# A change to a kernel

A Trainium2 kernel in Tile for eight cores. Each change is traced through the code before it is run; then its result is given, and at the end why.

## The inputs

From the reference program:

~~~python
kernel_name = 'mk_decoder_preln_d1_seqx_r8_c6dde1'
~~~

The reference program's inputs, by name, type and shape, before any split over the cores:

~~~text
x: bfloat16 [32, 64, 256]
ctx_1024: bfloat16 [32, 64, 128]
fside_BxSx2_0: bfloat16 [32, 64, 2]
L0_attn_Wq: bfloat16 [256, 2048]
L0_attn_bq: bfloat16 [2048]
L0_attn_Wk: bfloat16 [256, 128]
L0_attn_bk: bfloat16 [128]
L0_attn_Wv: bfloat16 [256, 128]
L0_attn_bv: bfloat16 [128]
L0_attn_Wo: bfloat16 [2048, 256]
L0_attn_bo: bfloat16 [256]
L0_xattn_Wq: bfloat16 [256, 256]
L0_xattn_Wkv: bfloat16 [128, 512]
L0_xattn_Wout: bfloat16 [256, 256]
L0_xattn_bout: bfloat16 [256]
L0_ffn_gate_w: bfloat16 [16, 256]
L0_ffn_expert_up_w: bfloat16 [16, 352, 256]
L0_ffn_expert_down_w: bfloat16 [16, 256, 176]
L0_ffn_shared_up_w: bfloat16 [704, 256]
L0_ffn_shared_down_w: bfloat16 [256, 352]
~~~

## The kernel

This version passes the check below.

~~~python
DBG=[]
import math
import ml_dtypes
import numpy as np
import concourse.bass as bass
from concourse.libnrt import PhysicalAddress, get_dma_mask_from_physical, logical_to_physical_core_id
from concourse import mybir
BF = mybir.dt.bfloat16
F32 = mybir.dt.float32
ACT = mybir.ActivationFunctionType
ALU = mybir.AluOpType
AX = mybir.AxisListType
ALL = ("core_a", "core_b", "hbm")
GROUP = [list(range(8))]
MAGIC = 12582912.0
def input_shard_spec():
    return {
        "x": (ALL, None, None),
        "ctx_1024": (ALL, None, None),
        "fside_BxSx2_0": (ALL, None, None),
        "L0_ffn_expert_up_w": (ALL, None, None),
        "L0_ffn_expert_down_w": (ALL, None, None),
    }
def _consts():
    ident = np.eye(128, dtype=np.float32)
    neg = np.zeros((4, 32, 2, 2, 2, 64), np.float32)
    for g in range(4):
        for hf in range(2):
            for j in range(2):
                for i in range(2):
                    neg[g, hf * 16 + g * 4 + 2 * j + i, hf, j, i, :] = -1.0
    neg = neg.reshape(128, 512)
    sel = np.zeros((32, 4, 384), np.float32)
    for i in range(4):
        src = [2 * i] * 176 + [2 * i + 1] * 176 + [8] * 32
        for j, e in enumerate(src):
            sel[e, i, j] = 1.0
    sel = np.tile(sel.reshape(32, 1536), (2, 1))
    bf = np.concatenate([ident, neg], axis=1).astype(ml_dtypes.bfloat16)
    sel = sel.astype(ml_dtypes.bfloat16)
    f = np.zeros((128, 36), np.float32)
    for p in range(128):
        f[p, (p % 32) // 8] = 1.0
    k = 4
    for fn in range(2):
        for ax in range(2):
            for half in range(2):
                for pr in range(2):
                    sgn = -1.0 if (fn == 0 and pr == 0) else 1.0
                    f[:, k] = sgn * (10000.0 ** (-half / 2.0)) / (2 * math.pi)
                    f[:, k + 16] = 0.25 if fn == 1 else 0.0
                    k += 1
    return bf, f, sel
def kernel(tc, ins, outs):
    nc = tc.nc
    out = outs[0]
    cb, cf, cs_ = _consts()
    cb_d = nc.inline_tensor(cb, name="k_const_bf")
    cs_d = nc.inline_tensor(cs_, name="k_const_sel")
    cf_d = nc.inline_tensor(cf, name="k_const_f32")
    MS = {mybir.EngineType.PE, mybir.EngineType.DVE, mybir.EngineType.Activation, mybir.EngineType.Pool}
    with (
        tc.sbuf_pool(name="sb", bufs=1) as sb,
        tc.sbuf_pool(name="wk", bufs=5) as wk,
        tc.psum_pool(name="psa", bufs=2) as psa,
        tc.psum_pool(name="psb", bufs=2) as psb,
        tc.psum_pool(name="psf", bufs=3) as psf,
        tc.psum_pool(name="psc", bufs=1) as psc,
        tc.manual_schedule(engines=MS),
    ):
        nps = [0]
        P = "ab"
        I32 = mybir.dt.int32
        isq8 = 1.0 / math.sqrt(8.0)
        def bank(pool, dtype=F32):
            nps[0] += 1
            p = {"a": psa, "b": psb, "f": psf}[pool]
            tt = p.tile([128, 512 if dtype == F32 else 1024], dtype, tag=pool, name=f"{pool}{nps[0]}")
            DBG.append(tt)
            return tt
        def S(shape, dtype, name):
            return sb.tile(shape, dtype, name=name)
        xt = S([128, 2, 256], BF, "xt")
        pos = S([128, 2, 2], BF, "pos")
        cfs = S([128, 36], F32, "cfs")
        cst = S([128, 640], BF, "cst")
        sel = S([64, 4, 384], BF, "sel")
        zt = S([128, 256], BF, "zt")
        nc.vector.memset(zt[:], 0.0)
        wkv = S([128, 2, 256], BF, "wkv")
        bcol = S([128, 2], BF, "bcol")
        bvbc = S([64, 128], BF, "bvbc")
        bobc = S([128, 256], BF, "bobc")
        boutbc = S([128, 256], BF, "boutbc")
        ctxn = S([128, 2, 128], BF, "ctxn")
        wkv2 = S([128, 512], BF, "wkv2")
        unat = S([88, 8, 256], BF, "unat")
        dnat = S([128, 2, 384], BF, "dnat")
        snat = S([32, 2, 256], BF, "snat")
        cnat = S([96, 2, 256], BF, "cnat")
        cdnat = S([128, 2, 96], BF, "cdnat")
        wo = S([128, 16, 256], BF, "wo")
        wq2 = S([128, 2, 256], BF, "wq2")
        wout = S([128, 2, 256], BF, "wout")
        gnat = S([16, 256], BF, "gnat")
        def rowbc(name, n):
            return ins[name][:].rearrange("(o n) -> o n", o=1).to_broadcast([n, ins[name].shape[0]])
        xin = ins["x"][:].flatten_outer_dims().rearrange("(t p) h -> p t h", p=128)
        shu = ins["L0_ffn_shared_up_w"][:].rearrange("(g r) h -> r g h", g=2)
        shd = ins["L0_ffn_shared_down_w"][:].rearrange("(a p) i -> p a i", p=128)
        woin = ins["L0_attn_Wo"][:].rearrange("(h p) n -> p h n", p=128)
        nc.sync.dma_start(out=xt[:], in_=xin)
        nc.scalar.dma_start(out=pos[:], in_=ins["fside_BxSx2_0"][:].flatten_outer_dims().rearrange("(t p) c -> p t c", p=128))
        nc.sync.dma_start(out=cst[:, 0:128], in_=cb_d[:, 0:128])
        nc.scalar.dma_start(out=cfs[:], in_=cf_d[:])
        nc.sync.dma_start(out=wkv[:, :, 128:256], in_=ins["L0_attn_Wv"][:].rearrange("(c p) d -> p c d", p=128))
        nc.scalar.dma_start(out=wkv[:, :, 0:128], in_=ins["L0_attn_Wk"][:].rearrange("(c p) d -> p c d", p=128))
        nc.gpsimd.dma_start(out=bcol[:, 0:1], in_=ins["L0_attn_bk"][:].rearrange("(p o) -> p o", o=1))
        nc.gpsimd.dma_start(out=bcol[:, 1:2], in_=ins["L0_attn_bv"][:].rearrange("(p o) -> p o", o=1))
        for k in range(4):
            if k == 2:
                nc.sync.dma_start(out=bvbc[:], in_=rowbc("L0_attn_bv", 64))
            if k == 3:
                nc.sync.dma_start(out=bobc[:], in_=rowbc("L0_attn_bo", 128))
            nc.sync.dma_start(out=wo[:, k * 4 : (k + 1) * 4, :], in_=woin[:, k * 4 : (k + 1) * 4, :])
        nc.sync.dma_start(out=ctxn[:], in_=ins["ctx_1024"][:].flatten_outer_dims().rearrange("(t p) c -> p t c", p=128))
        nc.sync.dma_start(out=wkv2[:], in_=ins["L0_xattn_Wkv"][:])
        nc.sync.dma_start(out=wq2[:], in_=ins["L0_xattn_Wq"][:].rearrange("(c p) n -> p c n", p=128))
        nc.sync.dma_start(out=unat[:], in_=ins["L0_ffn_expert_up_w"][:].rearrange("e (q p) h -> p (e q) h", p=88))
        pid = nc.sync.partition_id()
        nc.sync.dma_start(out=snat[:], in_=shu[bass.ds(pid * 32, 32), :, :])
        nc.sync.dma_start(out=dnat[:, :, 352:384], in_=shd[:, :, bass.ds(pid * 32, 32)])
        for a in range(2):
            nc.sync.dma_start(
                out=dnat[:, a, 0:352].rearrange("p (e i) -> p e i", e=2),
                in_=ins["L0_ffn_expert_down_w"][:, a * 128 : (a + 1) * 128, :].rearrange("e p i -> p e i"),
            )
        nc.sync.dma_start(out=cst[:, 128:640], in_=cb_d[:, 128:640])
        nc.sync.dma_start(out=boutbc[:], in_=rowbc("L0_xattn_bout", 128))
        nc.sync.dma_start(out=wout[:], in_=ins["L0_xattn_Wout"][:].rearrange("(c p) n -> p c n", p=128))
        nc.sync.dma_start(out=cnat[:], in_=shu[256:352, :, :])
        nc.sync.dma_start(out=cdnat[:], in_=shd[:, :, 256:352])
        nc.sync.dma_start(out=gnat[:], in_=ins["L0_ffn_gate_w"][:])
        nc.sync.dma_start(out=sel[:], in_=cs_d[:].rearrange("p (r n) -> p r n", r=4))
        ident = cst[:, 0:128]
        neg = cst[:, 128:640].rearrange("p (f j n) -> p f j n", f=2, j=2)
        vbd = [S([128, 2, 16, 18], BF, f"vbd{t}") for t in range(2)]
        cwTs = [S([64, 128], BF, f"cwT{t}") for t in range(2)]
        grp = [S([128, 8], F32, f"grp{t}") for t in range(2)]
        cw = [S([128, 2, 32], BF, f"cw{t}") for t in range(2)]
        mxs = [[S([128, 2, 4, 4], BF, f"mx{t}{h}") for h in range(2)] for t in range(2)]
        xb = S([128, 2, 256], F32, "xb")
        lnc = S([128, 2], F32, "lnc")
        nc.gpsimd.memset(lnc[:, 0:1], 1e-5)
        nc.gpsimd.memset(lnc[:, 1:2], -0.5)
        def pool_prep():
            for t in range(2):
                nc.gpsimd.memset(vbd[t][:], 0.0)
                nc.gpsimd.memset(vbd[t][0:64, :, :, 8:9], 1.0)
                nc.gpsimd.memset(vbd[t][64:128, :, :, 17:18], 1.0)
                nc.gpsimd.memset(grp[t][:], -3e38)
                for h in range(2):
                    nc.gpsimd.memset(mxs[t][h][:], 0.0)
                nc.gpsimd.memset(cw[t][:], 0.0)
                nc.gpsimd.memset(cw[t][:, :, 8:9], 1.0)
        def pool_xb():
            for t in range(2):
                nc.gpsimd.tensor_add(xb[:, t, :], xt[:, t, :], bobc[:])
        raw = S([128, 2, 16], F32, "raw")
        trn = S([128, 2, 16], F32, "trn")
        tab = S([128, 2, 2, 16, 8], BF, "tab")
        warm = S([1, 1], F32, "warm")
        bcf = S([128, 2], F32, "bcf")
        def rope_table():
            nc.vector.tensor_mul(
                raw[:].rearrange("p t (f a b) -> p t f a b", f=2, a=2),
                pos[:].unsqueeze(2).unsqueeze(4).to_broadcast([128, 2, 2, 2, 4]),
                cfs[:, 4:20].rearrange("p (f a b) -> p f a b", f=2, a=2).unsqueeze(1).to_broadcast([128, 2, 2, 2, 4]),
            )
            yield
            nc.vector.tensor_add(raw[:], raw[:], cfs[:, 20:36].unsqueeze(1).to_broadcast([128, 2, 16]))
            yield
            nc.vector.tensor_scalar(trn[:], raw[:], MAGIC, MAGIC, ALU.add, ALU.subtract)
            yield
            nc.vector.tensor_sub(raw[:], raw[:], trn[:])
            nc.scalar.activation(
                tab[:].rearrange("p t f h c -> p (t f) h c"),
                raw[:].rearrange("p t (f c) -> p (t f) c", f=2).unsqueeze(2).to_broadcast([128, 4, 16, 8]),
                ACT.Sin, scale=6.2831850,
            )
            nc.scalar.activation(warm[:], tab[0:1, 0, 0, 0, 0:1], ACT.Exp)
            yield
        def layernorm(x_ap, name, xn, pool=False):
            st = S([128, 6], F32, name + "_st")
            mv = S([128, 2], F32, name + "_mv")
            rs = S([128, 1], F32, name + "_rs")
            nc.vector.bn_stats(st[:], x_ap)
            yield
            nc.vector.bn_aggr(mv[:], st[:])
            yield
            if pool:
                ve = S([128, 1], F32, name + "_v")
                nc.gpsimd.tensor_add(ve[:], mv[:, 1:2], lnc[:, 0:1])
                nc.gpsimd.tensor_tensor(rs[:], ve[:], lnc[:, 1:2], ALU.pow)
                yield
            else:
                vv = S([128, 1], F32, name + "_v")
                y0 = S([128, 1], F32, name + "_y")
                hh = S([128, 1], F32, name + "_h")
                qq = S([128, 1], F32, name + "_q")
                nc.vector.tensor_scalar(vv[:], mv[:, 1:2], 1e-5, 64.0 / 9.0, ALU.add, ALU.mult)
                yield
                nc.vector.tensor_scalar(y0[:].bitcast(I32), vv[:].bitcast(I32), -0.5, 1597463007.0, ALU.mult, ALU.add)
                yield
                nc.vector.scalar_tensor_tensor(hh[:], y0[:], vv[:], y0[:], ALU.mult, ALU.mult)
                yield
                nc.vector.scalar_tensor_tensor(qq[:], hh[:], 10.0 / 3.0, hh[:], ALU.subtract, ALU.mult)
                yield
                nc.vector.scalar_tensor_tensor(rs[:], qq[:], 5.0, y0[:], ALU.add, ALU.mult)
                yield
            nc.vector.tensor_scalar(xn[:], x_ap, mv[:, 0:1], rs[:], ALU.subtract, ALU.mult)
            yield
        def to_T(xn, dst, pool, act=False):
            pb = bank(pool, BF)
            for c in range(2):
                nc.tensor.transpose(pb[:, c * 128 : (c + 1) * 128], xn[:, c * 128 : (c + 1) * 128], ident)
            yield
            (nc.scalar.copy if act else nc.vector.tensor_copy)(dst[:], pb[:, 0:256].rearrange("p (c n) -> p c n", c=2))
            yield
        def rope(eng, pa, pbk, t, dst, name):
            t1 = S([128, 2, 128], BF, name + "_t1")
            t2 = S([128, 2, 128], BF, name + "_t2")
            eng.tensor_mul(t1[:], pa, csT[:, t, 1, :].unsqueeze(1).to_broadcast([128, 2, 128]))
            yield
            eng.tensor_mul(t2[:], pbk, csT[:, t, 0, :].unsqueeze(1).to_broadcast([128, 2, 128]))
            yield
            eng.tensor_add(dst, t1[:], t2[:])
            yield
        wos = S([128, 256], BF, "wos")
        pw = [None]
        def wo_mm(k):
            if k == 0:
                pw[0] = bank("f")
            for h in range(4 * k, 4 * k + 4):
                nc.tensor.matmul(pw[0][:, 0:256], ident, wo[:, h, :], start=(h == 0), stop=(h == 15))
            if k == 3:
                nc.scalar.copy(wos[:], pw[0][:, 0:256])
        wloc = S([128, 3, 768], BF, "wloc")
        wall = [S([128, 8, 768], BF, f"wall{j}") for j in range(3)]
        def weight_prep():
            for hf in range(2):
                pb = bank("f", BF)
                for e in range(2):
                    for q in range(4):
                        gu, k = q // 2, q % 2
                        o = gu * 384 + e * 176 + k * 88
                        nc.tensor.transpose(pb[:, o : o + 88], unat[:, e * 4 + q, hf * 128 : (hf + 1) * 128], ident[0:88, 0:88])
                for gu in range(2):
                    o = gu * 384 + 352
                    nc.tensor.transpose(pb[:, o : o + 32], snat[:, gu, hf * 128 : (hf + 1) * 128], ident[0:32, 0:32])
                nc.scalar.copy(
                    wloc[:, :, hf * 256 : (hf + 1) * 256].rearrange("p j (g n) -> p g j n", g=2),
                    pb[:, 0:768].rearrange("p (g j n) -> p g j n", g=2, j=3),
                )
                yield
            pb = bank("f", BF)
            for t in range(3):
                for a in range(2):
                    o = t * 256 + a * 128
                    nc.tensor.transpose(pb[:, o : o + 128], dnat[:, a, t * 128 : (t + 1) * 128], ident)
            nc.scalar.copy(wloc[:, :, 512:768], pb[:, 0:768].rearrange("p (j n) -> p j n", j=3))
            yield
            with tc.collective(replica_groups=GROUP, shared_outs=[w[:] for w in wall], sems=3) as cc:
                incs = []
                for j in range(3):
                    incs.append(cc.remote_dma_broadcast_einops(wall[j][:], wloc[:, j, :], remote_sem=cc.sems[j], repeat="R p f -> S p R f"))
                for j in range(3):
                    cc.wait_inc(cc.sems[j], incs[j], acquire=[wall[j][:]])
            yield
        cup = S([128, 384], BF, "cup")
        cdn = S([96, 256], BF, "cdn")
        gateT = S([128, 2, 16], BF, "gateT")
        def common_prep():
            pb = bank("a", BF)
            for hf in range(2):
                for gu in range(2):
                    o = (hf * 2 + gu) * 96
                    nc.tensor.transpose(pb[:, o : o + 96], cnat[:, gu, hf * 128 : (hf + 1) * 128], ident[0:96, 0:96])
            for a in range(2):
                nc.tensor.transpose(pb[0:96, 384 + a * 128 : 384 + (a + 1) * 128], cdnat[:, a, :], ident)
            for c in range(2):
                nc.tensor.transpose(pb[:, 640 + c * 16 : 640 + (c + 1) * 16], gnat[:, c * 128 : (c + 1) * 128], ident[0:16, 0:16])
            nc.scalar.copy(cup[:], pb[:, 0:384])
            nc.scalar.copy(cdn[:], pb[0:96, 384:640])
            nc.scalar.copy(gateT[:], pb[:, 640:672].rearrange("p (c n) -> p c n", c=2))
        def swapped(w, dst):
            wv = w.rearrange("p c (n two) -> p c n two", two=2)
            dv = dst.rearrange("p c (n two) -> p c n two", two=2)
            for i in range(2):
                nc.gpsimd.tensor_copy(dv[:, :, :, i], wv[:, :, :, 1 - i])
        csT = S([128, 2, 2, 128], BF, "csT")
        kbd = [S([128, 2, 2, 4, 64], BF, f"kbd{t}") for t in range(2)]
        wk2s = S([128, 1, 256], BF, "wk2s")
        wvs = S([128, 2, 16, 8], BF, "wvs")
        ctxT = S([128, 256], BF, "ctxT")
        wq2s = S([128, 2, 256], BF, "wq2s")
        def ctx_pre_cs():
            pb = bank("f", BF)
            for t in range(2):
                for fn in range(2):
                    o = (t * 2 + fn) * 128
                    nc.tensor.transpose(pb[:, o : o + 128], tab[:, t, fn].rearrange("p a b -> p (a b)"), ident)
            nc.scalar.copy(csT[:].rearrange("p t f n -> p (t f n)"), pb[:, 0:512])
        def ctx_vw():
            nc.gpsimd.tensor_copy(wvs[:], wkv2[:, 256:512].rearrange("p (n i d) -> p i n d", i=2, d=8))
        def ctx_swaps():
            swapped(wkv2[:, 0:256].unsqueeze(1), wk2s[:])
            swapped(wq2[:], wq2s[:])
        def ctx_pre():
            pb = bank("f", BF)
            for t in range(2):
                nc.tensor.transpose(pb[:, t * 128 : (t + 1) * 128], ctxn[:, t, :], ident)
            nc.scalar.copy(ctxT[:], pb[:, 0:256])
        def ctx_side(t):
            sl = slice(t * 128, (t + 1) * 128)
            pk = bank("f")
            for hf in range(2):
                nc.tensor.matmul(pk[:, hf * 128 : (hf + 1) * 128], wkv2[:, hf * 128 : (hf + 1) * 128], ctxT[:, sl], start=True, stop=True)
            for hf in range(2):
                nc.tensor.matmul(pk[:, 256 + hf * 128 : 256 + (hf + 1) * 128], wk2s[:, 0, hf * 128 : (hf + 1) * 128], ctxT[:, sl], start=True, stop=True)
            pks = S([128, 512], BF, f"pks{t}")
            nc.scalar.copy(pks[:], pk[:])
            yield
            kr = S([128, 2, 128], BF, f"kr{t}")
            pk4 = pks[:].rearrange("p (s f n) -> p s f n", s=2, f=2)
            yield from rope(nc.gpsimd, pk4[:, 0], pk4[:, 1], t, kr[:], f"rk{t}")
            for i in range(4):
                dst, src = kbd[t][:, :, :, i, :], kr[:].rearrange("p f (b n) -> p f b n", b=2)
                if i < 2 and t == 1:
                    nc.gpsimd.tensor_scalar(dst, src, cfs[:, i : i + 1], None, ALU.mult)
                elif i < 2:
                    nc.vector.tensor_scalar(dst, src, cfs[:, i : i + 1], None, ALU.mult)
                else:
                    nc.scalar.activation(dst, src, ACT.Copy, scale=cfs[:, i : i + 1])
            yield
        def ctx_v():
            pv2 = bank("f")
            for b in range(4):
                for i in range(2):
                    nc.tensor.matmul(pv2[i * 64 : (i + 1) * 64, b * 128 : (b + 1) * 128], ctxT[:, b * 64 : (b + 1) * 64], wvs[:, i].rearrange("p n d -> p (n d)"), start=True, stop=True)
            def copies(t):
                for i in range(2):
                    nc.scalar.copy(vbd[t][i * 64 : (i + 1) * 64, :, :, i * 9 : i * 9 + 8], pv2[i * 64 : (i + 1) * 64, t * 256 : (t + 1) * 256].rearrange("p (b n d) -> p b n d", b=2, d=8))
            return copies
        x1 = S([128, 2, 256], F32, "x1")
        x1b = S([128, 2, 256], F32, "x1b")
        x2 = S([128, 2, 256], F32, "x2")
        xn3T = [S([128, 2, 128], BF, f"xn3T{t}") for t in range(2)]
        def front(t):
            xn = S([128, 256], BF, f"xn1{t}")
            xnT = S([128, 2, 128], BF, f"xnT{t}")
            yield from layernorm(xt[:, t, :], f"ln1{t}", xn)
            yield from to_T(xn, xnT, P[t])
            pkv = bank(P[t])
            for s in (1, 0):
                for c in range(2):
                    nc.tensor.matmul(pkv[:, s * 128 : (s + 1) * 128], wkv[:, c, s * 128 : (s + 1) * 128], xnT[:, c, :], start=(c == 0), stop=(c == 1))
            yield
            kT = S([128, 128], BF, f"kT{t}")
            vT = S([128, 128], BF, f"vT{t}")
            nc.vector.tensor_scalar(vT[:], pkv[:, 128:256], bcf[:, 1:2], 1.0 / 128.0, ALU.add, ALU.mult)
            nc.vector.tensor_scalar(kT[:], pkv[:, 0:128], bcf[:, 0:1], None, ALU.add)
            yield
            pv = bank(P[t])
            for bb in range(2):
                for c in range(2):
                    nc.tensor.matmul(pv[0:64, bb * 128 : (bb + 1) * 128], xnT[:, c, bb * 64 : (bb + 1) * 64], wkv[:, c, 128:256], start=(c == 0), stop=(c == 1))
            ps = bank(P[t])
            for bb in range(2):
                nc.tensor.matmul(ps[bb * 64 : (bb + 1) * 64, 0:64], vT[:, bb * 64 : (bb + 1) * 64], kT[:, bb * 64 : (bb + 1) * 64], start=True, stop=True)
            yield
            nmx = S([128, 1], F32, f"nmx{t}")
            nc.vector.tensor_reduce(nmx[:], ps[:, 0:64], AX.X, ALU.max, negate=True)
            pr = S([128, 64], BF, f"pr{t}")
            rsum = S([128, 1], F32, f"rsum{t}")
            nc.scalar.activation(pr[:], ps[:, 0:64], ACT.Exp, bias=nmx[:], accum_out=rsum[:])
            vn = S([64, 2, 128], BF, f"vn{t}")
            nc.vector.tensor_add(vn[:], pv[0:64, 0:256].rearrange("p (b d) -> p b d", b=2), bvbc[:].unsqueeze(1).to_broadcast([64, 2, 128]))
            yield
            pb = bank(P[t], BF)
            nc.tensor.transpose(pb[0:64, 0:128], pr[:], ident)
            yield
            pT = S([64, 128], BF, f"pT{t}")
            nc.vector.tensor_copy(pT[:], pb[0:64, 0:128])
            rin = S([128, 1], F32, f"rin{t}")
            nc.vector.reciprocal(rin[:], rsum[:])
            yield
            po = bank(P[t])
            for bb in range(2):
                nc.tensor.matmul(po[:, bb * 64 : (bb + 1) * 64], vn[:, bb, :], pT[:, bb * 64 : (bb + 1) * 64], start=True, stop=True)
            yield
            oT = S([128, 128], BF, f"oT{t}")
            nc.vector.tensor_copy(oT[:], po[:, 0:128])
            yield
            pwo = bank(P[t])
            nc.tensor.matmul(pwo[:, 0:256], oT[:], wos[:], start=True, stop=True)
            yield
            nc.vector.scalar_tensor_tensor(x1[:, t, :], pwo[:, 0:256], rin[:], xb[:, t, :], ALU.mult, ALU.add)
            yield
        def x1_bias(t):
            nc.gpsimd.tensor_add(x1b[:, t, :], x1[:, t, :], boutbc[:])
        pms = [["a", "a", "b", "b"], ["f", "f", "f", "b"]]
        pls = [["a", "a", "b", "b"], ["f", "f", "f", "b"]]
        def cross(t):
            xn = S([128, 256], BF, f"xn2{t}")
            xnT = S([128, 2, 128], BF, f"xn2T{t}")
            yield from layernorm(x1[:, t, :], f"ln2{t}", xn, pool=t == 1)
            yield from to_T(xn, xnT, "af"[t])
            pq = bank("af"[t])
            for s, w in ((0, wq2), (1, wq2s)):
                for hf in range(2):
                    o = s * 256 + hf * 128
                    for c in range(2):
                        nc.tensor.matmul(pq[:, o : o + 128], w[:, c, hf * 128 : (hf + 1) * 128], xnT[:, c, :], start=(c == 0), stop=(c == 1))
            yield
            qr = S([128, 2, 128], BF, f"qr{t}")
            pq4 = pq[:].rearrange("p (s f n) -> p s f n", s=2, f=2)
            yield from rope(nc.vector, pq4[:, 0], pq4[:, 1], t, qr[:], f"rq{t}")
            pm = {}
            def p1_logits(gs):
                for g in gs:
                    pm[g] = bank(pms[t][g])
                for bb in range(2):
                    for hf in range(2):
                        for g in gs:
                            r0 = g * 32
                            nc.tensor.matmul(
                                pm[g][bb * 64 : (bb + 1) * 64, hf * 256 : (hf + 1) * 256],
                                qr[r0 : r0 + 32, hf, bb * 64 : (bb + 1) * 64],
                                kbd[t][r0 : r0 + 32, hf, bb].rearrange("p i n -> p (i n)"),
                                start=True, stop=True,
                            )
            def p1_max(g):
                nc.vector.tensor_reduce(mxs[t][g // 2][:, :, g, :], pm[g][:].rearrange("p (f i n) -> p f i n", f=2, i=4), AX.X, ALU.max)
            pl, plv = {}, {}
            def p2_logits(gs):
                for g in gs:
                    pl[g] = bank(pls[t][g])
                    plv[g] = pl[g][:].rearrange("p (f j n) -> p f j n", f=2, j=2)
                first = True
                for hf in range(2):
                    for j in range(2):
                        for bb in range(2):
                            for g in gs:
                                r0 = g * 32
                                nc.tensor.matmul(
                                    plv[g][:, hf, j, bb * 64 : (bb + 1) * 64],
                                    kbd[t][r0 : r0 + 32, hf, bb, 2 * j : 2 * j + 2, :].rearrange("p i n -> p (i n)"),
                                    qr[r0 : r0 + 32, hf, bb * 64 : (bb + 1) * 64],
                                    start=first, stop=False, skip_group_check=True,
                                )
                            first = False
            def p2_max(gs):
                mT = mTs[gs[0] // 2]
                for hf in range(2):
                    for j in range(2):
                        for g in gs:
                            r0 = g * 32
                            nc.tensor.matmul(plv[g][:, hf, j, :], neg[r0 : r0 + 32, hf, j, :], mT[r0 : r0 + 32, :], start=False, stop=(hf == 1 and j == 1), skip_group_check=True)
                if t == 1 and gs[0] == 0:
                    p2_logits((2, 3))
                for g in gs:
                    e_ = S([128, 2, 2, 128], BF, f"e{t}{g}")
                    nc.scalar.activation(e_[:], plv[g], ACT.Exp, scale=isq8)
                    ex.append(e_)
            def max_T(h):
                pmT[h] = bank("f" if t == 0 else "ab"[h])
                for g in (2 * h, 2 * h + 1):
                    nc.tensor.matmul(pmT[h][g * 32 : (g + 1) * 32, 0:128], mxs[t][h][:].rearrange("p f g i -> p (f g i)"), ident, start=True, stop=True)
            ex, pmT = [], {}
            mTs = [S([128, 128], BF, f"mT{t}{h}") for h in range(2)]
            p1_logits((0, 1, 2, 3) if t == 0 else (0, 1))
            yield
            p1_max(0)
            yield
            p1_max(1)
            yield
            if t == 1:
                p1_logits((2, 3))
            max_T(0)
            p2_logits((0, 1))
            yield
            if t == 1:
                p1_max(2)
                yield
            nc.scalar.copy(mTs[0][0:64, :], pmT[0][0:64, 0:128])
            yield
            p2_max((0, 1))
            yield
            if t == 0:
                p1_max(2)
            yield
            p1_max(3)
            yield
            max_T(1)
            yield
            if t == 0:
                p2_logits((2, 3))
            nc.vector.tensor_copy(mTs[1][64:128, :], pmT[1][64:128, 0:128])
            yield
            p2_max((2, 3))
            yield
            pa = bank(P[t])
            pav = pa[:, 0:288].rearrange("p (n c) -> p n c", c=18)
            for g in range(4):
                for bb in range(2):
                    for hf in range(2):
                        for j in range(2):
                            pair = hf * 8 + g * 2 + j
                            nc.tensor.matmul(pav[bb * 64 : (bb + 1) * 64, pair, :], ex[g][:, hf, j, bb * 64 : (bb + 1) * 64], vbd[t][:, bb, pair, :], start=True, stop=True)
                yield
            pav4 = pa[:, 0:288].rearrange("p (n c) -> p n c", c=9)
            ri = S([128, 32], F32, f"ri{t}")
            nc.vector.reciprocal(ri[:], pav4[:, :, 8])
            yield
            at = S([128, 256], BF, f"at{t}")
            nc.vector.tensor_mul(at[:].rearrange("p (n d) -> p n d", d=8), pav4[:, :, 0:8], ri[:].unsqueeze(2).to_broadcast([128, 32, 8]))
            yield
            atT = S([128, 2, 128], BF, f"atT{t}")
            yield from to_T(at, atT, P[t], act=t == 0)
            px = bank(P[t])
            for c in range(2):
                nc.tensor.matmul(px[:, 0:256], atT[:, c, :], wout[:, c, :], start=(c == 0), stop=(c == 1))
            yield
            nc.vector.tensor_add(x2[:, t, :], px[:, 0:256], x1b[:, t, :])
            yield
            xn3 = S([128, 256], BF, f"xn3{t}")
            yield from layernorm(x2[:, t, :], f"ln3{t}", xn3, pool=t == 0)
            yield from to_T(xn3, xn3T[t], P[t])
        def route(t):
            xnT = xn3T[t]
            pg = bank(P[t])
            for c in range(2):
                nc.tensor.matmul(pg[:, 0:16], xnT[:, c, :], gateT[:, c, :], start=(c == 0), stop=(c == 1))
            yield
            gmx = S([128, 1], F32, f"gmx{t}")
            nc.vector.tensor_reduce(gmx[:], pg[:, 0:16], AX.X, ALU.max, negate=True)
            ge = S([128, 16], F32, f"ge{t}")
            gs = S([128, 1], F32, f"gs{t}")
            gx = S([128, 16], F32, f"gx{t}")
            gt = S([128, 16], F32, f"gt{t}")
            gd = S([128, 16], F32, f"gd{t}")
            nc.vector.tensor_scalar(gx[:], pg[:, 0:16], gmx[:], 0.5, ALU.add, ALU.mult)
            nc.scalar.activation(gt[:], gx[:], ACT.Tanh)
            nc.vector.tensor_reduce(grp[t][:, 0:4], pg[:, 0:16].rearrange("p (g e) -> p g e", g=4), AX.X, ALU.max)
            yield
            g8 = S([128, 8], F32, f"g8{t}")
            nc.vector.max(g8[:], grp[t][:])
            yield
            pen = S([128, 4], F32, f"pen{t}")
            nc.vector.tensor_scalar(pen[:], grp[t][:, 0:4], g8[:, 1:2], -1e30, ALU.is_lt, ALU.mult)
            yield
            mk = S([128, 16], F32, f"mk{t}")
            nc.vector.tensor_add(mk[:].rearrange("p (g e) -> p g e", g=4), pg[:, 0:16].rearrange("p (g e) -> p g e", g=4), pen[:].unsqueeze(2).to_broadcast([128, 4, 4]))
            yield
            k8 = S([128, 8], F32, f"k8{t}")
            nc.vector.max(k8[:], mk[:])
            nc.vector.tensor_scalar(gd[:], gt[:], -1.0, 1.0, ALU.mult, ALU.add)
            nc.vector.reciprocal(gx[:], gd[:])
            nc.vector.scalar_tensor_tensor(ge[:], gt[:], 1.0, gx[:], ALU.add, ALU.mult, accum_out=gs[:])
            yield
            wsel = S([128, 16], F32, f"wsel{t}")
            ws = S([128, 1], F32, f"ws{t}")
            nc.vector.scalar_tensor_tensor(wsel[:], mk[:], k8[:, 3:4], ge[:], ALU.is_ge, ALU.mult, accum_out=ws[:])
            yield
            den = S([128, 1], F32, f"den{t}")
            nc.vector.scalar_tensor_tensor(den[:], gs[:], 1e-20, ws[:], ALU.mult, ALU.add)
            yield
            rden = S([128, 1], F32, f"rden{t}")
            nc.vector.reciprocal(rden[:], den[:])
            yield
            nc.vector.tensor_scalar(cw[t][:, :, 0:8], wsel[:].rearrange("p (g e) -> p g e", g=2), rden[:], None, ALU.mult)
            yield
            pb = bank(P[t], BF)
            nc.tensor.transpose(pb[0:64, 0:128], cw[t][:].rearrange("p h e -> p (h e)"), ident)
            yield
            nc.vector.tensor_copy(cwTs[t][:], pb[0:64, 0:128])
            yield
        acc = psc.tile([128, 512], F32, name="acc")
        y = [S([128, 256], BF, f"y{t}") for t in range(2)]
        def warm_pe(n):
            for _ in range(2 * n):
                nc.tensor.matmul(acc[:, 256:512], zt[:, 0:128], zt[:, 0:256], start=True, stop=True)
        class Ffn:
            def __init__(self, t):
                self.t, self.x, self.cw = t, xn3T[t], cwTs[t]
                self.ac = acc[:, t * 256 : (t + 1) * 256]
                self.pool = ["ffa", "fba"][t]
                self.sl, self.pu, self.su, self.cs, self.hd = {}, {}, {}, {}, {}
            def common(self):
                pgu = self.pgu = bank("a")
                for gu in range(2):
                    for c in range(2):
                        nc.tensor.matmul(pgu[0:96, gu * 128 : (gu + 1) * 128], cup[:, c * 192 + gu * 96 : c * 192 + (gu + 1) * 96], self.x[:, c, :], start=(c == 0), stop=(c == 1))
                self.thc = wk.tile([96, 128], F32, name="thc", tag="thc")
                nc.scalar.activation(self.thc[:], pgu[0:96, 0:128], ACT.Silu)
            def common_silu(self):
                self.hc = S([96, 128], BF, f"hc{self.t}")
                nc.vector.tensor_mul(self.hc[:], self.thc[:], self.pgu[0:96, 128:256])
            def common_down(self):
                nc.tensor.matmul(self.ac, self.hc[:], cdn[:], start=True, stop=False)
            def up(self, k):
                j, rs = k // 2, range(k % 2 * 4, k % 2 * 4 + 4)
                for gu in range(2):
                    pt = bank(self.pool[gu])
                    for i, r in enumerate(rs):
                        for c in range(2):
                            o = c * 256 + gu * 128
                            nc.tensor.matmul(pt[:, i * 128 : (i + 1) * 128], wall[j][:, r, o : o + 128], self.x[:, c, :], start=(c == 0), stop=(c == 1))
                    if gu == 0:
                        self.sl[k] = wk.tile([128, 512], BF, name="sl", tag="sl")
                        nc.scalar.activation(self.sl[k][:], pt[:], ACT.Silu)
                    else:
                        self.pu[k] = pt
            def mulu(self, k):
                self.su[k] = wk.tile([128, 512], BF, name="su", tag="su")
                nc.vector.tensor_mul(self.su[k][:], self.sl[k][:], self.pu[k][:])
            def comb(self, j):
                pc = [bank(self.pool[2]) for h in range(2)]
                for i in range(4):
                    for h in range(2):
                        r = slice(h * 32, h * 32 + 32)
                        nc.tensor.matmul(pc[h][:, i * 128 : (i + 1) * 128], sel[r, i, j * 128 : (j + 1) * 128], self.cw[r, :], start=True, stop=True)
                for h in range(2):
                    k = 2 * j + h
                    self.cs[k] = wk.tile([128, 512], BF, name="cs", tag="cs")
                    nc.scalar.copy(self.cs[k][:], pc[h][:])
            def mix(self, k):
                self.hd[k] = wk.tile([128, 512], BF, name="hd", tag="hd")
                (nc.gpsimd if self.t == 0 and k < 4 else nc.vector).tensor_mul(self.hd[k][:], self.su[k][:], self.cs[k][:])
            def down(self, k):
                j, rs = k // 2, range(k % 2 * 4, k % 2 * 4 + 4)
                for i, r in enumerate(rs):
                    nc.tensor.matmul(self.ac, self.hd[k][:, i * 128 : (i + 1) * 128], wall[j][:, r, 512:768], start=False, stop=(k == 5 and i == 3))
            def finish(self):
                nc.vector.tensor_add(y[self.t][:], self.ac, x2[:, self.t, :])
        every0 = S([128, 7, 256], BF, "every0")
        spans = [(1, 3), (3, 5), (5, 7), (7, 8)]
        every1 = [S([128, hi - lo, 256], BF, f"every1{lo}") for lo, hi in spans]
        def gather():
            outv = out[:].flatten_outer_dims().rearrange("(r t p) h -> t p r h", t=2, p=128)
            with tc.collective(replica_groups=GROUP, shared_outs=[every0[:]] + [e[:] for e in every1], sems=5) as cc:
                for arm in tc.SwitchCoreId([mybir.EngineType.Pool, mybir.EngineType.SP]):
                    rank = arm.logical % 8
                    phys = [logical_to_physical_core_id(arm.logical - rank + r, arm.node_id_4, trn_type="TRN2") for r in range(8)]
                    masks = [get_dma_mask_from_physical(p, phys[0]) for p in phys]
                    count = [bin(m).count("1") for m in masks]
                    if rank:
                        to = PhysicalAddress.from_phys(phys[0], node_id=arm.node_id_4)
                        p = [lo <= rank < hi for lo, hi in spans].index(True)
                        sends = [(every0[:, rank - 1, :], 0), (every1[p][:, rank - spans[p][0], :], 1 + p)]
                        for t, (dst, s) in enumerate(sends):
                            cc.remote_dma(dst, y[t][:], remote_sem=cc.sems[s], pid=to.pnc, routing_id=to.rid, dma_engine_mask=masks[rank])
                    else:
                        cc.wait_entry_barrier(synchronizes=[every0[:]] + [e[:] for e in every1])
                        nc.sync.dma_start(out=outv[0][:, 0, :], in_=y[0][:])
                        cc.wait_inc(cc.sems[0], sum(count[1:]), acquire=[every0[:]])
                        nc.sync.dma_start(out=outv[0][:, 1:8, :], in_=every0[:])
                        nc.sync.dma_start(out=outv[1][:, 0, :], in_=y[1][:])
                        for p, (lo, hi) in enumerate(spans):
                            cc.wait_inc(cc.sems[1 + p], sum(count[lo:hi]), acquire=[every1[p][:]])
                            nc.sync.dma_start(out=outv[1][:, lo:hi, :], in_=every1[p][:])
        def go(g, n=1):
            for _ in range(n):
                next(g, None)
        def alt(g, n, h, m=1):
            for _ in range(n):
                go(g)
                go(h, m)
        fA, fB, R = front(0), front(1), rope_table()
        X, Y = cross(0), cross(1)
        W = weight_prep()
        c0, c1 = ctx_side(0), ctx_side(1)
        RA, FA = route(0), Ffn(0)
        RB, FB = route(1), Ffn(1)
        pool_prep()
        pool_xb()
        warm_pe(9)
        go(fA, 4)
        go(R)
        go(fA)
        go(R)
        go(fA)
        go(R)
        go(fA)
        go(R)
        go(fA)
        nc.vector.tensor_copy(bcf[:], bcol[:])
        go(fA)
        go(fA)
        go(fB, 2)
        go(fA)
        wo_mm(0)
        go(fA)
        go(fB, 2)
        go(fA)
        wo_mm(1)
        go(fA)
        go(fB)
        go(fA)
        wo_mm(2)
        go(fA)
        go(fA)
        ctx_pre_cs()
        go(fB, 3)
        wo_mm(3)
        go(fA)
        ctx_pre()
        go(fB)
        go(fA, 1)
        go(fB)
        ctx_swaps()
        ctx_vw()
        go(c0)
        go(fA, 1)
        go(fB)
        go(X, 1)
        go(fB)
        go(c1)
        go(X, 2)
        go(fB)
        warm_pe(1)
        go(X, 1)
        go(c0, 3)
        go(fB)
        go(X, 4)
        warm_pe(2)
        go(fB)
        warm_pe(1)
        go(X, 1)
        go(fB)
        go(X, 1)
        go(fB)
        go(X, 1)
        go(c0, 1)
        go(c1, 3)
        go(c1, 1)
        go(W)
        go(fB)
        go(fB)
        go(W)
        go(X, 3)
        go(fB)
        warm_pe(1)
        go(X, 1)
        go(Y, 3)
        go(X, 2)
        go(W)
        go(W)
        v_copies = ctx_v()
        go(X, 2)
        v_copies(0)
        go(X, 1)
        warm_pe(1)
        go(X, 2)
        x1_bias(0)
        x1_bias(1)
        go(Y, 1)
        go(X, 1)
        go(Y, 1)
        go(X, 1)
        go(Y, 1)
        go(X, 1)
        v_copies(1)
        go(Y, 1)
        go(X, 2)
        warm_pe(1)
        go(X, 2)
        go(Y, 3)
        go(X, 2)
        go(Y, 1)
        warm_pe(1)
        go(X, 1)
        go(Y, 1)
        go(X, 1)
        go(Y, 1)
        common_prep()
        go(X, 1)
        warm_pe(1)
        go(Y, 1)
        go(X, 1)
        go(X, 1)
        go(Y, 1)
        go(Y, 1)
        go(Y, 1)
        go(Y, 1)
        warm_pe(3)
        go(X, 2)
        go(Y, 1)
        go(Y, 1)
        go(Y, 1)
        go(X, 1)
        go(Y, 1)
        go(X, 1)
        nc.scalar.activation(warm[:], lnc[0:1, 0:1], ACT.Silu)
        go(X, 1)
        go(RA, 1)
        go(RA, 2)
        FA.common()
        FA.up(0)
        go(Y, 4)
        go(RA, 4)
        FA.mulu(0)
        FA.up(1)
        go(RA, 1)
        go(Y, 1)
        go(RA, 1)
        go(Y, 1)
        go(RA, 1)
        FA.up(2)
        go(Y, 1)
        FA.mulu(1)
        go(RA, 1)
        go(Y, 1)
        go(RA, 1)
        FA.common_silu()
        go(Y, 1)
        FA.comb(0)
        FA.common_down()
        FA.mix(0)
        FA.mix(1)
        go(Y, 1)
        go(Y, 1)
        FA.mulu(2)
        FA.up(3)
        go(Y, 2)
        FA.comb(1)
        FA.mulu(3)
        go(Y, 4)
        FA.up(4)
        FA.down(0)
        go(Y, 1)
        go(Y, 1)
        FA.mix(2)
        FA.mix(3)
        FA.down(1)
        go(Y, 1)
        go(RB, 1)
        FA.mulu(4)
        go(RB, 2)
        FA.up(5)
        FA.comb(2)
        FA.down(2)
        go(RB, 4)
        FA.mulu(5)
        FA.down(3)
        FB.common()
        FB.up(0)
        go(RB, 1)
        FA.mix(4)
        go(RB, 1)
        FA.mix(5)
        go(RB, 1)
        FA.down(4)
        go(RB, 1)
        FA.down(5)
        FB.common_silu()
        go(RB, 1)
        FA.finish()
        FB.mulu(0)
        FB.comb(0)
        FB.up(1)
        FB.mulu(1)
        FB.mix(0)
        FB.mix(1)
        FB.up(2)
        FB.comb(1)
        FB.common_down()
        FB.mulu(2)
        FB.mix(2)
        FB.down(0)
        FB.up(3)
        FB.mulu(3)
        FB.mix(3)
        FB.down(1)
        FB.comb(2)
        FB.up(4)
        FB.mulu(4)
        FB.mix(4)
        FB.down(2)
        FB.up(5)
        FB.mulu(5)
        FB.mix(5)
        FB.down(3)
        FB.down(4)
        FB.down(5)
        FB.finish()
        gather()
        print('DBGT', type(DBG[0]), [a for a in dir(DBG[0]) if not a.startswith('__')][:80])
~~~

## The check

Each version is built for the chip and then run in the instruction-level simulator with its race detector on. The run must end, and the outputs must be finite and agree with the reference within bounds. A version can fail by a data race, a semaphore race, a deadlock, NaN or inf, wrong values, a read of memory that it has not written, or a refusal by the build. The simulator fills memory that was never written with NaN and refuses most reads of bytes that still belong to an earlier tile. Tile gives a tile its slot at its first write; tiles of one tag take their slots in the order in which the code first writes them, while other ready work may be reordered; a deadlock over slots is found when the kernel is built.

## Change 1, to the kernel above

~~~diff
--- before.py
+++ after.py
@@ -1,4 +1,3 @@
-DBG=[]
 import math
 import ml_dtypes
 import numpy as np
@@ -62,9 +61,7 @@
     with (
         tc.sbuf_pool(name="sb", bufs=1) as sb,
         tc.sbuf_pool(name="wk", bufs=5) as wk,
-        tc.psum_pool(name="psa", bufs=2) as psa,
-        tc.psum_pool(name="psb", bufs=2) as psb,
-        tc.psum_pool(name="psf", bufs=3) as psf,
+        tc.psum_pool(name="psw", bufs=1) as psw,
         tc.psum_pool(name="psc", bufs=1) as psc,
         tc.manual_schedule(engines=MS),
     ):
@@ -72,12 +69,14 @@
         P = "ab"
         I32 = mybir.dt.int32
         isq8 = 1.0 / math.sqrt(8.0)
+        rings = {"a": [0, 1], "b": [2, 3], "f": [4, 5, 6]}
         def bank(pool, dtype=F32):
             nps[0] += 1
-            p = {"a": psa, "b": psb, "f": psf}[pool]
-            tt = p.tile([128, 512 if dtype == F32 else 1024], dtype, tag=pool, name=f"{pool}{nps[0]}")
-            DBG.append(tt)
-            return tt
+            if isinstance(pool, str):
+                ring = rings[pool]
+                ring.append(ring.pop(0))
+                pool = ring[-1]
+            return psw.tile([128, 512 if dtype == F32 else 1024], dtype, name=f"p{pool}n{nps[0]}", offset=2048 * pool)
         def S(shape, dtype, name):
             return sb.tile(shape, dtype, name=name)
         xt = S([128, 2, 256], BF, "xt")
@@ -344,7 +343,7 @@
                     nc.scalar.activation(dst, src, ACT.Copy, scale=cfs[:, i : i + 1])
             yield
         def ctx_v():
-            pv2 = bank("f")
+            pv2 = bank(6)
             for b in range(4):
                 for i in range(2):
                     nc.tensor.matmul(pv2[i * 64 : (i + 1) * 64, b * 128 : (b + 1) * 128], ctxT[:, b * 64 : (b + 1) * 64], wvs[:, i].rearrange("p n d -> p (n d)"), start=True, stop=True)
@@ -409,14 +408,14 @@
             yield
         def x1_bias(t):
             nc.gpsimd.tensor_add(x1b[:, t, :], x1[:, t, :], boutbc[:])
-        pms = [["a", "a", "b", "b"], ["f", "f", "f", "b"]]
-        pls = [["a", "a", "b", "b"], ["f", "f", "f", "b"]]
+        pms = [[0, 1, 2, 3], [4, 6, 5, 3]]
+        pls = [[0, 1, 2, 3], [4, 6, 5, 2]]
         def cross(t):
             xn = S([128, 256], BF, f"xn2{t}")
             xnT = S([128, 2, 128], BF, f"xn2T{t}")
             yield from layernorm(x1[:, t, :], f"ln2{t}", xn, pool=t == 1)
-            yield from to_T(xn, xnT, "af"[t])
-            pq = bank("af"[t])
+            yield from to_T(xn, xnT, ["a", 4][t])
+            pq = bank(["a", 5][t])
             for s, w in ((0, wq2), (1, wq2s)):
                 for hf in range(2):
                     o = s * 256 + hf * 128
@@ -474,7 +473,7 @@
                     nc.scalar.activation(e_[:], plv[g], ACT.Exp, scale=isq8)
                     ex.append(e_)
             def max_T(h):
-                pmT[h] = bank("f" if t == 0 else "ab"[h])
+                pmT[h] = bank([[4, 5], ["a", 3]][t][h])
                 for g in (2 * h, 2 * h + 1):
                     nc.tensor.matmul(pmT[h][g * 32 : (g + 1) * 32, 0:128], mxs[t][h][:].rearrange("p f g i -> p (f g i)"), ident, start=True, stop=True)
             ex, pmT = [], {}
@@ -794,14 +793,16 @@
         go(Y, 1)
         go(Y, 1)
         go(Y, 1)
-        warm_pe(3)
+        warm_pe(1)
         go(X, 2)
         go(Y, 1)
         go(Y, 1)
-        go(Y, 1)
-        go(X, 1)
-        go(Y, 1)
-        go(X, 1)
+        warm_pe(1)
+        go(Y, 1)
+        go(X, 1)
+        go(Y, 1)
+        go(X, 1)
+        warm_pe(2)
         nc.scalar.activation(warm[:], lnc[0:1, 0:1], ACT.Silu)
         go(X, 1)
         go(RA, 1)
@@ -896,4 +897,3 @@
         FB.down(5)
         FB.finish()
         gather()
-        print('DBGT', type(DBG[0]), [a for a in dir(DBG[0]) if not a.startswith('__')][:80])
~~~

### Trace

1. Hunks, in order.
 - `DBG=[]` and the final `print` are removed, along with `DBG.append(tt)` in `bank`.
 - Pools `psa` (2), `psb` (2) and `psf` (3) become one pool `psw`, bufs=1; `psc` stays.
 - `bank` takes a string (rotating through `rings`) or an integer, and places a uniquely named tile at `offset=2048 * pool`.
 - `ctx_v` pins `pv2` to bank 6.
 - `pms`/`pls` become bank numbers. For t=1, logits of g=3 go to bank 3, then 2.
 - `cross(1)` takes bank 4 for its transposes and 5 for `pq`. `max_T` takes 4, 5 for t=0 and "a", 3 for t=1.
 - `warm_pe(3)` becomes 1+1+2 at three places. The `go` lines around it keep their count and order (X,2; Y,3; X; Y; X).

2. Names and space. Are there leftover readers of removed names? `DBG` and `psa/psb/psf` occur only in removed lines. Offsets run from 0 to 6*2048 = 12288, ending at 14336 bytes; `acc` needs 512*4 = 2048. The sum is 16384, exactly the 8 banks of a partition. A BF tile is 1024*2 = 2048 bytes, so no tile straddles a bank. How the builder treats `offset=` is not in the printed lines. The sum fits if overlapping tiles share bytes, as the argument evidently intends.

3. Ring rule. `ring.append(ring.pop(0)); pool = ring[-1]` yields 0,1,0,1 for "a", 2,3,2,3 for "b", 4,5,6 for "f". Integer calls do not advance a ring, so a pinned tile can meet a ring tile. The question for every allocation: is the earlier tile's last read issued before the new tile's first write? If not, PE would wait on a read that comes later and may itself depend on PE work queued behind that write.

4. Front. fA takes 0 (transpose), 1 (`pkv`), 0 (`pv`), 1 (`ps`), 0, 1 (`po`), 0 (`pwo`). `pv` and `ps` are both read at its step 14, before step 15 takes 0. fB takes 2,3,2,3,2,3,2 likewise. On "f": `pw`=4 from `wo_mm(0)` to the copy in `wo_mm(3)`, `ctx_pre_cs`=5, `ctx_pre`=6, c0 `pk`=4 (after `wo_mm(3)`), c1 `pk`=5, W: 6, 4, 5. Each of these copies is issued in the same step as its matmuls, `pw` apart. No overlap.

5. X enters the pinned banks. Its transpose takes "a" → 1 and `pq` → 0. Step 15 writes pm in 0,1,2,3. Does fB still own 2? The sequence is `go(X, 3)` (X14), `go(fB)` (fB20, whose `scalar_tensor_tensor` reads `pwo` in 2), `warm_pe(1)`, `go(X, 1)` (X15). fB is finished, and rope read `pq` at X12 and X13. Clear.

6. X18 runs `max_T(0)` in bank 4 and `p2_logits((0,1))` in 0,1. Bank 4 last held W2, copied in its step; 0 and 1 were reduced at X16 and X17. `ctx_v` takes 6 just before X18; W1's tile there was copied long before. X23's `max_T(1)` takes 5, last W3, copied. X24 takes 2 and 3 after `p1_max(2)` at X21 and `p1_max(3)` at X22.

7. Y against X. `go(Y, 3)` is layernorm only. Y5 transposes into 4; X19's `nc.scalar.copy(mTs[0]...)` was its last reader, and it is issued before. Y6 copies. Y7 puts `pq` in 5; X24's `tensor_copy(mTs[1]...)` came earlier. Y8 and Y9 read both halves. Y11 writes pm in 4 and 6. Does `pv2` still live in 6? `v_copies(0)` follows X19 and `v_copies(1)` precedes Y7, so both reads are past. `v_copies(1)` closes the handover of this pinned 6.

8. Y14 writes 5 (`pq` already read) and 3 (X's pl[3], exp at X25, earlier), `max_T(0)` on "a", and pl in 4 and 6 after Y12 and Y13. The "a" ring meanwhile: `pa`=1 at X26 (pl[1] exp at X20), X32=0, `common_prep`=1 (`pa` last read at X31), `px`=0 (X33 copied), Y's `max_T(0)`=1 (after `common_prep`'s three copies). All handed over.

9. Y17 is the place where PE could wait on a later read: inside `p2_max((0, 1))`, `p2_logits((2, 3))` writes 5 and 2, while `p1_max(3)` comes only at Y19. With pm[3] in bank 3 and pl[3] in bank 2, no wait on Y19 arises; bank 5 was reduced at Y15, and bank 2 last held X's pl[2], exp at X25. Y20's `max_T(1)` takes 3 after Y19. Y21 copies it. The choice of 3 then 2 avoids the wait.

10. Back to rings. Next "b" is 3: Y23's `pa`=3, after Y21. Y29=2 (pl[3] exp Y22), Y31=3 (`pa` read by Y28), Y41=2, RB1=3, `FB.up(0)` second half=2, RB11=3, `FB.up(1)`=2 after `FB.mulu(0)`, `up(2)`=3 after RB12's copy. "a": X40=0 (after X35 read `px`), RA1=1 (Y16 read), `FA.common`=0 (X41 copied), RA11=1 (`pg` last read RA5), `FA.comb(0)`=0,1 after `common_silu` and RA12. `FB.common`=0 after `FA.comb(2)`'s copies; `FB.comb(0)`=1,0 after `FB.common_silu`.

11. Next "f" is 6: `FA.up(0)`=6,4, after Y17's exps on 4 and 6; Y is at step 22. `up(1)`=5,6: 5 exp'd at Y22, 6's Silu already issued. `up(2)`=4,5 after `mulu(0)`; `up(3)`=6,4 after `mulu(1)`; `up(4)`=5,6 after `mulu(2)`; `up(5)`=4,5 after `mulu(3)`. `FB.up(0)` takes 6 after `mulu(4)`, `up(1)` 4, later 5, 6, each with its Silu issued. Every reuse points backward in one program order, so the waits contain no cycle.

12. Accumulation. The Trainium skill's PSUM page says a `first_mm` clears a whole bank on the quadrants written. In `p2_logits` `first` turns False after the bb=0 trip, so each of the pl banks gets one start and the rest overwrite or add correctly. Do two open groups share a bank? pl tiles of t=1 are 4, 6, 5, 2, distinct, and `neg` matmuls finish before each exp. Row tiles writing together at Y11 and Y14 go to distinct banks (4,6 and 5,3), which satisfies that page's rule against different row tiles in one bank.

13. Warm matmuls. They write `acc[:, 256:512]`, all before `FA.common_down` starts the first group; total goes from 3 to 4 calls. No reader touches that half before `FB.common_down` with start=True. PE order is the issue order, so no effect on values.

14. Weighing. Bank handovers all close; the riskiest is bank 6 from `pv2` to Y's pm[1], closed by `v_copies(1)` before Y11, with Y17's bank 2 next. What remains is whether overlapping offset tiles are accepted and ordered by the builder, on which the printed lines are silent. A pass is the forecast; a build refusal or a race from `offset` would be the way it went wrong.

Verdict before the run: it passes the check (chance of passing: 84 in 100).

### Result

The version passed the check.

## Why change 1 passed

A near version deadlocked:

~~~text
concourse.bass_interp.DeadlockException: Deadlock detected!
Tile p6n34_615 (needed by I-616, InstMatmult from kernel.py::225) is waiting for a slot of tag 'offset=12288 bytes=2048 bufs=1 align_bytes=32' of pool 'psw' (bufs=1); all of that tag's slots are held by p6n29_560.
If the tiles on a line above must be live at the same time, raise bufs= for their tag or give some of them another tag.
If tiles on the same bytes must be live at the same time, give one of them other bytes, for example with offset= or a larger ring window.
Core 0, ins I-617, InstMatmult from kernel.py::225 deadlocked waiting for instruction I-616, InstMatmult from kernel.py::225 to start in instruction I-617
[cut]
~~~

From that version to this one:

~~~diff
--- before.py
+++ after.py
@@ -344,5 +344,5 @@
             yield
         def ctx_v():
-            pv2 = bank("f")
+            pv2 = bank(6)
             for b in range(4):
                 for i in range(2):
@@ -409,12 +409,12 @@
         def x1_bias(t):
             nc.gpsimd.tensor_add(x1b[:, t, :], x1[:, t, :], boutbc[:])
-        pms = [["a", "a", "b", "b"], ["f", "f", "f", "b"]]
-        pls = [["a", "a", "b", "b"], ["f", "f", "f", "b"]]
+        pms = [[0, 1, 2, 3], [4, 6, 5, 3]]
+        pls = [[0, 1, 2, 3], [4, 6, 5, 2]]
         def cross(t):
             xn = S([128, 256], BF, f"xn2{t}")
             xnT = S([128, 2, 128], BF, f"xn2T{t}")
             yield from layernorm(x1[:, t, :], f"ln2{t}", xn, pool=t == 1)
-            yield from to_T(xn, xnT, "af"[t])
-            pq = bank("af"[t])
+            yield from to_T(xn, xnT, ["a", 4][t])
+            pq = bank(["a", 5][t])
             for s, w in ((0, wq2), (1, wq2s)):
                 for hf in range(2):
@@ -474,5 +474,5 @@
                     ex.append(e_)
             def max_T(h):
-                pmT[h] = bank("f" if t == 0 else "ab"[h])
+                pmT[h] = bank([[4, 5], ["a", 3]][t][h])
                 for g in (2 * h, 2 * h + 1):
                     nc.tensor.matmul(pmT[h][g * 32 : (g + 1) * 32, 0:128], mxs[t][h][:].rearrange("p f g i -> p (f g i)"), ident, start=True, stop=True)
@@ -794,12 +794,14 @@
         go(Y, 1)
         go(Y, 1)
-        warm_pe(3)
+        warm_pe(1)
         go(X, 2)
         go(Y, 1)
         go(Y, 1)
-        go(Y, 1)
-        go(X, 1)
-        go(Y, 1)
-        go(X, 1)
+        warm_pe(1)
+        go(Y, 1)
+        go(X, 1)
+        go(Y, 1)
+        go(X, 1)
+        warm_pe(2)
         nc.scalar.activation(warm[:], lnc[0:1, 0:1], ACT.Silu)
         go(X, 1)
~~~

The handover to look at is bank 6. `pv2 = bank(6)` stays live until `v_copies(1)`, which the schedule issues only after X25. In between, at Y5, cross(1) writes its transposes. The line that keeps them off bank 6 is `yield from to_T(xn, xnT, ["a", 4][t])`: bank 4 last held `pmT[0]`, read by X19's `nc.scalar.copy(mTs[0]...)`, issued earlier. `pq` goes to 5 after X24, and bank 6 is rewritten only at Y11, after `v_copies(1)`.

The near version drew all of these from the "f" ring. Counting `bank` calls, n29 is `pv2` in bank 6, X's two `max_T` tiles are n30 in 4 and n33 in 5, and n34 is Y5's transpose tile, back in 6. The message names exactly that: p6n34 waits for the slot held by p6n29. The cycle is likely this: `v_copies(1)` sits on ScalarE behind X25's exps, which need X24's matmuls, which sit on TensorE behind n34.

The deciding rule comes from the message and the code: with bufs=1 a tile at a fixed offset waits for that one slot, so its predecessor's last read must not depend on the waiter or, where `tc.manual_schedule` fixes its engine's order as here, on work queued behind it on its engine. In the kernel before the change, `psf` had three interchangeable slots under one tag, so n34 could likely take the free one.

On a chip. No chip run of this version is shown, and a pass in the simulator leaves that open.

The trace in hindsight. The forecast was right. Step 7 decided it, naming bank 6 and closing it with `v_copies(1)`; the near version's message names `pv2`'s hold on that bank, though the tile waiting there is Y5's transpose tile and not Y11's pm[1].

Step 13 is false: "total goes from 3 to 4 calls". The calls go from 1 to 3 there; the arguments sum from 3 to 4, so the matmuls go from 6 to 8. Step 11 is false in "later 5, 6, each with its Silu issued": bank 5 at `FB.up(2)` last held FA's `pu[5]`, freed by `FA.mulu(5)`, not by a Silu. Both conclusions stand.

Steps 2 and 14 left the builder's handling of `offset=` open; the pass and the message's per-offset tag settle that it accepts such tiles and tracks their slots.

To carry over. When a rotating PSUM pool is replaced by tiles at fixed offsets under `tc.manual_schedule`, list the tiles of each bank in code order and check that the earlier tile's last read does not sit, on its engine's queue, behind work that needs the later tile's matmuls or any matmul queued after them on TensorE.
